# PE filler matmuls in the second layer's wide attention and expert blocks, with the top-k rank reduction and the Exp/Silu table loads reordered

A Trainium2 kernel in raw Bass, reviewed for correctness before it was run.

## The reference

~~~python
import numpy as np
import jax
import jax.numpy as jnp
def _softmax(x, axis=-1):
    return jax.nn.softmax(x, axis=axis)
def _gelu(x):
    return jax.nn.gelu(x, approximate=True)
def _silu(x):
    return jax.nn.silu(x)
def _sigmoid(x):
    return jax.nn.sigmoid(x)
def _layernorm(x, axis=-1, eps=1e-05):
    m = jnp.mean(x, axis=axis, keepdims=True)
    v = jnp.var(x, axis=axis, keepdims=True)
    return (x - m) / jnp.sqrt(v + eps)
def _scatter_add(tgt, idx, src, axis=0):
    return tgt.at[idx].add(src)
def _segment_sum(src, seg, n):
    return jax.ops.segment_sum(src, seg, n)
kernel_name = 'mk_adaln_d2_jaxref_r8_bf8220'
def setup_inputs(seed: int=0):
    np.random.seed(seed)
    _w = jnp.asarray
    def _L0_attn_setup():
        import jax, jax.numpy as jnp
        import numpy as np
        HIDDEN = 256
        HEADS = 16
        HEAD_DIM = HIDDEN // HEADS
        SCALE = 1.0 / np.sqrt(HEAD_DIM).astype(np.float32)
        key = jax.random.key(seed)
        k1, k2, k3, k4, k5 = jax.random.split(key, 5)
        B, QL = (8, 128)
        NB, BS = (32, 128)
        query = jax.random.normal(k1, (B, QL, HIDDEN), dtype=jnp.float32)
        kv_k = jax.random.normal(k2, (NB, BS, HIDDEN), dtype=jnp.float32)
        kv_v = jax.random.normal(k3, (NB, BS, HIDDEN), dtype=jnp.float32)
        Wq = jax.random.normal(k4, (HIDDEN, HIDDEN), dtype=jnp.float32) * (1.0 / np.sqrt(HIDDEN))
        Wo = jax.random.normal(k5, (HIDDEN, HIDDEN), dtype=jnp.float32) * (1.0 / np.sqrt(HIDDEN))
        return {'query': query, 'kv_k': kv_k, 'kv_v': kv_v, 'Wq': Wq, 'Wo': Wo}
    _L0_attn_in = _L0_attn_setup()
    def _L0_ffn_setup():
        import jax, jax.numpy as jnp
        import numpy as np
        B, S, D, E, FF, TOPK = (4, 256, 256, 8, 64, 2)
        key = jax.random.key(seed)
        k0, k1, k2, k3, k4 = jax.random.split(key, 5)
        x = jax.random.normal(k0, (B, S, D), dtype=jnp.float32)
        router_w = jax.random.normal(k1, (E, D), dtype=jnp.float32) * 0.02
        w1 = jax.random.normal(k2, (E, D, FF), dtype=jnp.float32) * 0.02
        w2 = jax.random.normal(k3, (E, FF, D), dtype=jnp.float32) * 0.02
        w3 = jax.random.normal(k4, (E, D, FF), dtype=jnp.float32) * 0.02
        return {'x': x, 'router_w': router_w, 'w1': w1, 'w2': w2, 'w3': w3}
    _L0_ffn_in = _L0_ffn_setup()
    _L0_c = _w((lambda *s: np.random.randn(*s).astype(np.float32) * 0.05)(1, 256))
    _L0_wmod = _w((lambda *s: np.random.randn(*s).astype(np.float32) * 0.05)(256, 6 * 256) * 256 ** (-0.5))
    def _L1_attn_setup():
        import jax, jax.numpy as jnp
        import numpy as np
        B, SQ, H = (2, 256, 256)
        NH = 16
        HN = H // NH
        key = jax.random.key(seed)
        ks = jax.random.split(key, 6)
        query = jax.random.normal(ks[0], (B, SQ, H), dtype=jnp.float32)
        k_in = jax.random.normal(ks[1], (B, SQ, H), dtype=jnp.float32)
        v_in = jax.random.normal(ks[2], (B, SQ, H), dtype=jnp.float32)
        Wqkv = jax.random.normal(ks[3], (3 * H, H), dtype=jnp.float32) * (1.0 / np.sqrt(H))
        Wproj = jax.random.normal(ks[4], (H, H), dtype=jnp.float32) * (1.0 / np.sqrt(H))
        bproj = jnp.zeros((H,), dtype=jnp.float32)
        return {'query': query, 'key': k_in, 'value': v_in, 'Wqkv': Wqkv, 'Wproj': Wproj, 'bproj': bproj}
    _L1_attn_in = _L1_attn_setup()
    def _L1_ffn_setup():
        import jax, jax.numpy as jnp
        import numpy as np
        B, S, D = (2, 256, 256)
        H, HD = (16, 128)
        E, K, I = (16, 6, 176)
        SI = 352
        EPS = 1e-06
        def rmsnorm(x, w):
            v = jnp.mean(jnp.square(x), axis=-1, keepdims=True)
            return x * jax.lax.rsqrt(v + EPS) * w
        key = jax.random.key(seed)
        ks = jax.random.split(key, 14)
        s = 0.02
        return {'hidden_states': jax.random.normal(ks[0], (B, S, D), jnp.float32), 'ln1_w': jnp.ones((D,), jnp.float32), 'ln2_w': jnp.ones((D,), jnp.float32), 'wq': jax.random.normal(ks[1], (D, H * HD), jnp.float32) * s, 'wk': jax.random.normal(ks[2], (D, H * HD), jnp.float32) * s, 'wv': jax.random.normal(ks[3], (D, H * HD), jnp.float32) * s, 'wo': jax.random.normal(ks[4], (H * HD, D), jnp.float32) * s, 'gate_w': jax.random.normal(ks[5], (E, D), jnp.float32) * s, 'eg_w': jax.random.normal(ks[6], (E, I, D), jnp.float32) * s, 'eu_w': jax.random.normal(ks[7], (E, I, D), jnp.float32) * s, 'ed_w': jax.random.normal(ks[8], (E, D, I), jnp.float32) * s, 'sg_w': jax.random.normal(ks[9], (SI, D), jnp.float32) * s, 'su_w': jax.random.normal(ks[10], (SI, D), jnp.float32) * s, 'sd_w': jax.random.normal(ks[11], (D, SI), jnp.float32) * s}
    _L1_ffn_in = _L1_ffn_setup()
    _L1_c = _w((lambda *s: np.random.randn(*s).astype(np.float32) * 0.05)(1, 256))
    _L1_wmod = _w((lambda *s: np.random.randn(*s).astype(np.float32) * 0.05)(256, 6 * 256) * 256 ** (-0.5))
    _d = {'L0_attn_query': _L0_attn_in['query'], 'L0_attn_kv_k': _L0_attn_in['kv_k'], 'L0_attn_kv_v': _L0_attn_in['kv_v'], 'L0_attn_Wq': _L0_attn_in['Wq'], 'L0_attn_Wo': _L0_attn_in['Wo'], 'L0_ffn_router_w': _L0_ffn_in['router_w'], 'L0_ffn_w1': _L0_ffn_in['w1'], 'L0_ffn_w2': _L0_ffn_in['w2'], 'L0_ffn_w3': _L0_ffn_in['w3'], 'L0_c': _L0_c, 'L0_wmod': _L0_wmod, 'L1_attn_key': _L1_attn_in['key'], 'L1_attn_value': _L1_attn_in['value'], 'L1_attn_Wqkv': _L1_attn_in['Wqkv'], 'L1_attn_Wproj': _L1_attn_in['Wproj'], 'L1_attn_bproj': _L1_attn_in['bproj'], 'L1_ffn_ln1_w': _L1_ffn_in['ln1_w'], 'L1_ffn_ln2_w': _L1_ffn_in['ln2_w'], 'L1_ffn_wq': _L1_ffn_in['wq'], 'L1_ffn_wk': _L1_ffn_in['wk'], 'L1_ffn_wv': _L1_ffn_in['wv'], 'L1_ffn_wo': _L1_ffn_in['wo'], 'L1_ffn_gate_w': _L1_ffn_in['gate_w'], 'L1_ffn_eg_w': _L1_ffn_in['eg_w'], 'L1_ffn_eu_w': _L1_ffn_in['eu_w'], 'L1_ffn_ed_w': _L1_ffn_in['ed_w'], 'L1_ffn_sg_w': _L1_ffn_in['sg_w'], 'L1_ffn_su_w': _L1_ffn_in['su_w'], 'L1_ffn_sd_w': _L1_ffn_in['sd_w'], 'L1_c': _L1_c, 'L1_wmod': _L1_wmod}
    _x0 = _d['L0_attn_query']
    _d['L0_attn_query'] = jax.random.normal(jax.random.fold_in(jax.random.key(seed), 1), (1, 1024, 256), dtype=_x0.dtype)
    del _x0
    return _d
def reference(L0_attn_query, L0_attn_kv_k, L0_attn_kv_v, L0_attn_Wq, L0_attn_Wo, L0_ffn_router_w, L0_ffn_w1, L0_ffn_w2, L0_ffn_w3, L0_c, L0_wmod, L1_attn_key, L1_attn_value, L1_attn_Wqkv, L1_attn_Wproj, L1_attn_bproj, L1_ffn_ln1_w, L1_ffn_ln2_w, L1_ffn_wq, L1_ffn_wk, L1_ffn_wv, L1_ffn_wo, L1_ffn_gate_w, L1_ffn_eg_w, L1_ffn_eu_w, L1_ffn_ed_w, L1_ffn_sg_w, L1_ffn_su_w, L1_ffn_sd_w, L1_c, L1_wmod):
    def _L0_attn_ref(query, kv_k, kv_v, Wq, Wo):
        import jax, jax.numpy as jnp
        import numpy as np
        HIDDEN = 256
        HEADS = 16
        HEAD_DIM = HIDDEN // HEADS
        SCALE = 1.0 / np.sqrt(HEAD_DIM).astype(np.float32)
        B, QL, _ = query.shape
        NB, BS, _ = kv_k.shape
        KV = NB * BS
        Q = (query @ Wq.T).reshape(B, QL, HEADS, HEAD_DIM)
        K = kv_k.reshape(KV, HEADS, HEAD_DIM)
        V = kv_v.reshape(KV, HEADS, HEAD_DIM)
        scores = jnp.einsum('bqhd,khd->bhqk', Q, K) * SCALE
        attn = jax.nn.softmax(scores, axis=-1)
        out = jnp.einsum('bhqk,khd->bqhd', attn, V).reshape(B, QL, HIDDEN)
        return out @ Wo.T
    def _L0_ffn_ref(x, router_w, w1, w2, w3):
        import jax, jax.numpy as jnp
        import numpy as np
        B, S, D, E, FF, TOPK = (4, 256, 256, 8, 64, 2)
        bsz, seq, dim = x.shape
        num_experts = router_w.shape[0]
        x_flat = x.reshape(-1, dim)
        expert_scores = x_flat @ router_w.T
        top_scores, selected = jax.lax.top_k(expert_scores, TOPK)
        top_scores = jax.nn.softmax(top_scores.astype(jnp.float32), axis=-1).astype(x.dtype)
        flat_expert_idx = selected.reshape(-1)
        num_tokens_per_expert = jnp.bincount(flat_expert_idx, length=num_experts)
        sorted_indices = jnp.argsort(flat_expert_idx, stable=True)
        scatter_indices = sorted_indices // TOPK
        x_gathered = x_flat[scatter_indices]
        scores_sorted = top_scores.reshape(-1)[sorted_indices]
        xb = x_gathered.astype(jnp.bfloat16)
        gs = num_tokens_per_expert.astype(jnp.int32)
        w1b = w1.astype(jnp.bfloat16)
        w2b = w2.astype(jnp.bfloat16)
        w3b = w3.astype(jnp.bfloat16)
        x1 = jax.lax.ragged_dot(xb, w1b, gs)
        x3 = jax.lax.ragged_dot(xb, w3b, gs)
        h = jax.nn.silu(x1) * x3
        routed = jax.lax.ragged_dot(h, w2b, gs).astype(x.dtype)
        weighted = routed * scores_sorted[:, None]
        out_flat = jnp.zeros_like(x_flat).at[scatter_indices].add(weighted)
        return out_flat.reshape(bsz, seq, dim)
    def _L1_attn_ref(query, key, value, Wqkv, Wproj, bproj):
        import jax, jax.numpy as jnp
        import numpy as np
        B, SQ, H = (2, 256, 256)
        NH = 16
        HN = H // NH
        b, sq, h = query.shape
        nh, hn = (NH, HN)
        norm = 1.0 / jnp.sqrt(jnp.asarray(hn, query.dtype))
        x = jnp.transpose(query, (1, 0, 2)).reshape(sq * b, h)
        mixed = x @ Wqkv.T
        mixed = mixed.reshape(sq, b, nh, 3, hn)
        q = mixed[..., 0, :]
        k = mixed[..., 1, :]
        v = mixed[..., 2, :]
        q = q.reshape(sq, b * nh, hn).transpose(1, 0, 2)
        k = k.reshape(sq, b * nh, hn).transpose(1, 0, 2)
        v = v.reshape(sq, b * nh, hn).transpose(1, 0, 2)
        attn = jnp.einsum('gqd,gkd->gqk', q, k) * norm
        attn = jax.nn.softmax(attn, axis=-1)
        ctx = jnp.einsum('gqk,gkd->gqd', attn, v)
        ctx = ctx.reshape(nh, b, sq, hn)
        ctx = jnp.transpose(ctx, (2, 1, 0, 3)).reshape(sq * b, h)
        out = ctx @ Wproj.T + bproj
        out = out.reshape(sq, b, h)
        return jnp.transpose(out, (1, 0, 2))
    def _L1_ffn_ref(hidden_states, ln1_w, ln2_w, wq, wk, wv, wo, gate_w, eg_w, eu_w, ed_w, sg_w, su_w, sd_w):
        import jax, jax.numpy as jnp
        import numpy as np
        B, S, D = (2, 256, 256)
        H, HD = (16, 128)
        E, K, I = (16, 6, 176)
        SI = 352
        EPS = 1e-06
        def rmsnorm(x, w):
            v = jnp.mean(jnp.square(x), axis=-1, keepdims=True)
            return x * jax.lax.rsqrt(v + EPS) * w
        b, s, d = hidden_states.shape
        x = hidden_states
        h = rmsnorm(x, ln1_w)
        q = (h @ wq).reshape(b, s, H, HD)
        k = (h @ wk).reshape(b, s, H, HD)
        v = (h @ wv).reshape(b, s, H, HD)
        scores = jnp.einsum('bqhd,bkhd->bhqk', q, k) / np.sqrt(HD).astype(np.float32)
        causal = jnp.tril(jnp.ones((s, s), bool))
        scores = jnp.where(causal, scores, jnp.float32(-1000000000.0))
        attn = jax.nn.softmax(scores, axis=-1)
        ao = jnp.einsum('bhqk,bkhd->bqhd', attn, v).reshape(b, s, H * HD) @ wo
        x = x + ao
        h = rmsnorm(x, ln2_w)
        t = h.reshape(-1, d)
        T = t.shape[0]
        logits = t @ gate_w.T
        probs = jax.nn.softmax(logits, axis=-1)
        topv, topi = jax.lax.top_k(probs, K)
        topv = topv / jnp.sum(topv, axis=-1, keepdims=True)
        cw = jnp.zeros((T, E), t.dtype).at[jnp.arange(T)[:, None], topi].add(topv)
        g = jnp.einsum('td,eid->eti', t, eg_w)
        u = jnp.einsum('td,eid->eti', t, eu_w)
        hh = jax.nn.silu(g) * u
        routed = jnp.einsum('eti,edi,te->td', hh, ed_w, cw)
        shared = jax.nn.silu(t @ sg_w.T) * (t @ su_w.T) @ sd_w.T
        out = x + (routed + shared).reshape(b, s, d)
        return out
    x = L0_attn_query
    mod = (_silu(L0_c) @ L0_wmod).reshape(L0_c.shape[0], 6, 1, -1)
    sa, ca, ga, sb, cb, gb = (mod[:, 0], mod[:, 1], mod[:, 2], mod[:, 3], mod[:, 4], mod[:, 5])
    ga = (2 * (ga >= 0) - 1) * jnp.maximum(jnp.abs(ga), 0.25)
    gb = (2 * (gb >= 0) - 1) * jnp.maximum(jnp.abs(gb), 0.25)
    h = _layernorm(x, axis=-1) * (1 + ca) + sa
    x = x + ga * _L0_attn_ref(h, L0_attn_kv_k, L0_attn_kv_v, L0_attn_Wq, L0_attn_Wo)
    h = _layernorm(x, axis=-1) * (1 + cb) + sb
    x = x + gb * _L0_ffn_ref(h, L0_ffn_router_w, L0_ffn_w1, L0_ffn_w2, L0_ffn_w3)
    mod = (_silu(L1_c) @ L1_wmod).reshape(L1_c.shape[0], 6, 1, -1)
    sa, ca, ga, sb, cb, gb = (mod[:, 0], mod[:, 1], mod[:, 2], mod[:, 3], mod[:, 4], mod[:, 5])
    ga = (2 * (ga >= 0) - 1) * jnp.maximum(jnp.abs(ga), 0.25)
    gb = (2 * (gb >= 0) - 1) * jnp.maximum(jnp.abs(gb), 0.25)
    h = _layernorm(x, axis=-1) * (1 + ca) + sa
    x = x + ga * _L1_attn_ref(h, L1_attn_key, L1_attn_value, L1_attn_Wqkv, L1_attn_Wproj, L1_attn_bproj)
    h = _layernorm(x, axis=-1) * (1 + cb) + sb
    x = x + gb * _L1_ffn_ref(h, L1_ffn_ln1_w, L1_ffn_ln2_w, L1_ffn_wq, L1_ffn_wk, L1_ffn_wv, L1_ffn_wo, L1_ffn_gate_w, L1_ffn_eg_w, L1_ffn_eu_w, L1_ffn_ed_w, L1_ffn_sg_w, L1_ffn_su_w, L1_ffn_sd_w)
    return x
_drawn_inputs = setup_inputs
def setup_inputs(seed=0):
    import zlib
    import numpy as np
    out = dict(_drawn_inputs(seed))
    spreads = {'L1_attn_bproj': (0.0, 1.699), 'L1_ffn_ln1_w': (1.0, 0.6), 'L1_ffn_ln2_w': (1.0, 0.6)}
    factors = {'L0_attn_kv_k': 8.0,
     'L0_attn_kv_v': 8.0,
     'L0_attn_Wq': 8.0,
     'L0_attn_Wo': 8.0,
     'L0_ffn_router_w': 8.0,
     'L0_ffn_w1': 8.0,
     'L0_ffn_w2': 8.0,
     'L0_ffn_w3': 8.0,
     'L0_c': 7.41,
     'L0_wmod': 7.815,
     'L1_attn_Wqkv': 2.789,
     'L1_attn_Wproj': 2.75,
     'L1_ffn_wq': 8.0,
     'L1_ffn_wk': 8.0,
     'L1_ffn_wv': 8.0,
     'L1_ffn_wo': 8.0,
     'L1_ffn_gate_w': 8.0,
     'L1_ffn_eg_w': 8.0,
     'L1_ffn_eu_w': 8.0,
     'L1_ffn_ed_w': 8.0,
     'L1_ffn_sg_w': 8.0,
     'L1_ffn_su_w': 8.0,
     'L1_ffn_sd_w': 8.0}
    for name, (base, spread) in spreads.items():
        noise = np.random.default_rng([zlib.crc32(name.encode()), seed]).standard_normal(out[name].shape)
        drawn = base * np.exp(spread * noise) if base else spread * noise
        out[name] = jnp.asarray(drawn.astype(out[name].dtype))
    for name, factor in factors.items():
        out[name] = (out[name] * factor).astype(out[name].dtype)
    return out
~~~

## The kernel before

This version passed the check below.

Parts that the change does not touch are left out, as marked.

~~~python
from contextlib import ExitStack
import numpy as np
import concourse.bass as bass
from concourse import mybir
F32 = mybir.dt.float32
BF16 = mybir.dt.bfloat16
F32R = mybir.dt.float32r
ALU = mybir.AluOpType
ACT = mybir.ActivationFunctionType
AX = mybir.AxisListType
P = 128
T = 1024
TT = T // P
D = 256
DC = D // P
H = 16
HD = 16
QH = 512
STRIP = 64
MROWS = 3
FIRST_ROW, LOW_K = 16, 32
TURN_ROWS = STRIP + MROWS
class Room:
# ... lines 24 to 26 left out
    def end(self):
        for s in self.cleared:
            self.nc.release_semaphore(s)
        numbers = [s.num for s in self.sems]
        self.nc.clear_and_free_semaphores(self.sems)
        self.cleared[:] = [self.nc.alloc_semaphore(name=f"{self.tag}_held{n}", num=n) for n in numbers]
    def sb(self, name, shape, dt=F32):
        return self.ctx.enter_context(self.nc.sbuf_tensor(f"{self.tag}_{name}", shape, dt))
    def sem(self, name):
        self.sems.append(self.nc.alloc_semaphore(name=f"{self.tag}_{name}"))
# ... lines 37 to 39 left out
CLEARED = []
# ... lines 41 to 47 left out
DIRECT = (H - 2, H - 1)
class Merge:
    PARTS = ((0, 8, 0), (8, DIRECT[0], 1))
    PIECES = ((0, 8), (8, 12), (12, DIRECT[0]))
    STEPS = 20
    PAIRS = 12
# ... lines 54 to 168 left out
    def select(self, dve):
        by_strip = self.ident[:, :].rearrange("p (g r) -> p r g", r=32)
        for n in range(2):
            dve.tensor_reduce(self.w_direct[:, n, D:D + 1], by_strip[:, HD:HD + 1, :], AX.X, ALU.add).then_inc(self.sel_ready, 1)
    def reciprocals(self, dve, n):
        rows = self.den_rows(n)
# ... lines 175 to 228 left out
class Attention:
# ... lines 230 to 388 left out
    def make_pick(self, dve):
# ... lines 390 to 393 left out
        for first in (FIRST_ROW, LOW_K):
            dve.tensor_copy(high[:, :, first:first + HD], one.broadcast_to([HD, 2, HD])).then_inc(self.pick_ready, 1)
        dve.tensor_copy(low[:, :, LOW_K + HD:STRIP], one.broadcast_to([HD, 2, HD])).then_inc(self.pick_ready, 1)
    def prepare(self, block):
        @block.gpsimd
# ... lines 399 to 403 left out
    def run(self, block, load_q, load_kr, q_loads, merge, projection, stats, front=None, weights=None, low_weights=None):
# ... lines 405 to 751 left out
        def _(dve):
            def first_pass_chunk(n):
# ... lines 754 to 763 left out
                dve.tensor_reduce(self.max_part[:, u % 2, qt, ch:ch + 1],
                                  psum[:, 2 * (n % 2):2 * (n % 2) + 2, :], AX.XY, ALU.max).then_inc(self.s1_free, 1)
                if c == steps - 1:
                    dve.wait_ge(self.s1_free, n + 1)
# ... lines 768 to 815 left out
        def _(act):
# ... lines 817 to 828 left out
            def load_table():
                act.wait_ge(self.zeros_ready, 1)
                act.activation(self.one[:, :], self.zeros[:, 0:1], ACT.Exp).then_inc(self.table_loaded, 1)
            def put_first_queries(half, bank):
                act.wait_ge(self.q_set, 1)
# ... lines 834 to 843 left out
            else:
# ... lines 845 to 854 left out
                projection.values(act)
            act.wait_ge(self.table_loaded, 1)
            put_row(0)
            for u in range(us):
                for j in range(nkt):
# ... lines 860 to 867 left out
                    act.activation(self.probs[:, p % self.pring, :], psum[:, self.bank_of(self.filling(j)), :],
                                   ACT.Exp).then_inc(self.exp_done, 1)
            if self.long:
                take_sums(us - 1)
            act.activation(self.one[:, :], self.zeros[:, 0:1], ACT.Sqrt).then_inc(self.table_loaded, 1)
            act.wait_ge(self.table_loaded, 2)
LN_EPS = 1e-5
RMS_EPS = 1e-6
class LowWeights:
    def __init__(self, nc, ctx, router_dram, gate_dram, up_dram, down_dram):
        def sb(name, shape, dt=F32):
            return ctx.enter_context(nc.sbuf_tensor(f"low_{name}", shape, dt))
# ... lines 880 to 912 left out
class Front:
    COL_BANK = 6
    ROWS = ((6, 0, 2, 5), (7, 0, 5, 5), (8, 0, 3, 7), (9, 0, 4, 7), (11, 1, 0, 6), (12, 1, 1, 6), (13, 1, 2, 4), (14, 1, 5, 4), (16, 1, 3, 7), (17, 1, 4, 7))
# ... lines 916 to 947 left out
    def register(self, block, attention, c_dram, wmod_dram, ident_dram, x_dram, extra_dram, extra, wq_dram):
# ... lines 949 to 995 left out
        def _(dve):
            done = [0]
            def step(ins, n=1):
                done[0] += n
                ins.then_inc(self.steps, 1)
                dve.wait_ge(self.steps, done[0])
            dve.memset(self.ones_bf[:, :], 1.0).then_inc(self.ones_ready, 1)
            dve.memset(self.ones[:, :], 1.0).then_inc(self.ones_ready, 1)
            dve.wait_ge(self.exp_ready, 1)
            dve.tensor_scalar(self.c_exp[:, :], self.c_exp[:, :], 1.0, None, ALU.add).then_inc(self.silu_steps, 1)
            dve.wait_ge(self.silu_steps, 1)
# ... lines 1007 to 1037 left out
        def _(act):
            act.wait_ge(self.c_loaded, 16)
            act.activation(self.c_exp[:, :], self.c[:, :], ACT.Exp, scale=-1.0).then_inc(self.exp_ready, 1)
            act.wait_ge(self.exp_ready, 1)
            act.wait_ge(self.ones_ready, 2)
            act.activation(self.root[:, :], self.ones[:, 0:1], ACT.Sqrt).then_inc(self.root_table, 1)
# ... lines 1044 to 1129 left out
def load_all(eng, loads, loaded):
    for dst, src in loads:
        eng.dma_start(dst, src).then_inc(loaded, 16)
    if loads:
        eng.wait_ge(loaded, 16 * len(loads))
def keep_busy(pe, psum, ident_bf, n, bank=7):
    for _ in range(n):
        pe.matmul(psum[:, bank, 0:P], ident_bf[:, :], ident_bf[:, :], start=True, stop=True)
# ... lines 1138 to 1283 left out
            dve.wait_ge(self.high_done, n + 1)
            dve.scalar_tensor_tensor(self.lows[i][:, c, cut], self.psum[:, 4 + n % 4, :], 0.25 if i == 0 else 1.0, self.highs[i][:, c, cut],
                                     ALU.mult, ALU.subtract).then_inc(self.low_done, 1)
def rank_experts(dve, scores, n_exp, s, above, rank, best, e, steps, done, less_ready):
    def step(ins):
        done[0] += 1
        ins.then_inc(steps, 1)
        dve.wait_ge(steps, done[0])
    step(dve.tensor_copy(s[:, :, :].rearrange("p t e -> p (t e)"), scores))
    step(dve.tensor_reduce(best[:, :], s[:, :, :], AX.X, ALU.max))
    dve.tensor_tensor(e[:, :, :], s[:, :, :], best[:, :].unsqueeze(2).broadcast_to([P, TT, n_exp]),
                      ALU.subtract).then_inc(less_ready, 1)
    for e_at in range(n_exp):
        for lo, hi, op in ((0, e_at, ALU.is_ge), (e_at, n_exp, ALU.is_gt)):
            if lo < hi:
                dve.tensor_tensor(above[:, :, e_at, lo:hi], s[:, :, lo:hi], s[:, :, e_at:e_at + 1].broadcast_to([P, TT, hi - lo]),
                                  op).then_inc(steps, 1)
                done[0] += 1
    dve.wait_ge(steps, done[0])
    step(dve.tensor_reduce(rank[:, :, :], above[:, :, :, :], AX.X, ALU.add))
def best_softmax(dve, n_exp, top, rank, e, total, steps, done, exp_ready, cw_ready):
    def step(ins):
        done[0] += 1
        ins.then_inc(steps, 1)
        dve.wait_ge(steps, done[0])
    step(dve.tensor_scalar(rank[:, :, :], rank[:, :, :], float(top), None, ALU.is_lt))
    dve.wait_ge(exp_ready, 1)
    step(dve.tensor_tensor(e[:, :, :], e[:, :, :], rank[:, :, :], ALU.mult))
    step(dve.tensor_reduce(total[:, :], e[:, :, :], AX.X, ALU.add))
    step(dve.reciprocal(total[:, :], total[:, :]))
    dve.tensor_tensor(e[:, :, :], e[:, :, :], total[:, :].unsqueeze(2).broadcast_to([P, TT, n_exp]),
                      ALU.mult).then_inc(cw_ready, 1)
def experts_low(nc, psum, h_t, h_bf, scale_col, bias_col, weights, ident, ident_bf, gate, x, stats):
    ff, hid, n_exp, top = 64, 512, 8, 2
    mt = hid // P
    with ExitStack() as ctx:
        normal = Normal(Room(nc, ctx, "n1", CLEARED))
        r = Room(nc, ctx, "low", CLEARED)
        s = r.sb("s", [P, TT, n_exp])
        above = r.sb("above", [P, TT, n_exp, n_exp])
        rank = r.sb("rank", [P, TT, n_exp])
        best = r.sb("best", [P, TT])
        e = r.sb("e", [P, TT, n_exp])
        total = r.sb("total", [P, TT])
        one = r.sb("one", [P, 2])
        w_router, w_bf, w2 = weights.router, weights.up, weights.down
        x1 = r.sb("x1", [P, 2, hid], BF16)
# ... lines 1331 to 1335 left out
        add = r.sb("add", [P, 2, 2 * D])
        s_full, steps, less_ready, exp_ready, cw_ready, one_set, table_loaded = (
            r.sem(n) for n in ("s_full", "steps", "less_ready", "exp_ready", "cw_ready", "one_set", "table_loaded"))
        full, x1_done, x3_done, silu_done = (r.sem(n) for n in ("full", "x1_done", "x3_done", "silu_done"))
        hid_done, hw_done, turned, hid_hi, hid_lo = (r.sem(n) for n in ("hid_done", "hw_done", "turned", "hid_hi", "hid_lo"))
# ... lines 1341 to 1350 left out
        def _(pe):
# ... lines 1352 to 1378 left out
            for t in range(TT):
                if t % 4 == 0:
                    normal.half_ready(pe, t // 4)
                for k in range(DC):
                    mm = pe.matmul(psum[:, 0, t * n_exp:(t + 1) * n_exp], h_t[:, k, t * P:(t + 1) * P], w_router[:, k, :],
                                   start=(k == 0), stop=(k == DC - 1))
            mm.then_inc(s_full, 1)
            up(0)
            up(1)
            keep_busy(pe, psum, ident_bf, 50)
            for t in range(TT + 1):
                if t < TT:
# ... lines 1391 to 1396 left out
        def _(act):
# ... lines 1398 to 1412 left out
            act.wait_ge(one_set, 1)
            act.activation(one[:, 1:2], one[:, 0:1], ACT.Exp).then_inc(table_loaded, 1)
            act.wait_ge(less_ready, 1)
            act.activation(e[:, :, :], e[:, :, :], ACT.Exp).then_inc(exp_ready, 1)
            take_hidden(0)
            silu(0)
            take_hidden(1)
            silu(1)
            for t in range(TT):
                high(t)
                if t + 2 < TT:
                    take_hidden(t + 2)
                    silu(t + 2)
            act.activation(one[:, 1:2], one[:, 0:1], ACT.Sqrt).then_inc(table_loaded, 1)
            act.wait_ge(table_loaded, 2)
        @block.vector
        def _(dve):
            def weigh(t):
# ... lines 1431 to 1436 left out
                dve.tensor_tensor(hid_w[:, t % 2, :].rearrange("p (e f) -> p e f", f=ff), hid_bf[:, t % 2, :].rearrange("p (e f) -> p e f", f=ff),
                                  e[:, t, :].unsqueeze(2).broadcast_to([P, n_exp, ff]), ALU.mult).then_inc(hw_done, 1)
            def low(t):
                dve.wait_ge(hid_hi, t + 1)
# ... lines 1441 to 1445 left out
                    dve.wait_ge(x_done, i - 1)
                dve.tensor_tensor(add[:, i % 2, :].rearrange("p (a n) -> p a n", n=D),
                                  psum[:, y_bank(i), :].rearrange("p (a n) -> p a n", n=D),
                                  gate.unsqueeze(1).broadcast_to([P, 2, D]), ALU.mult).then_inc(add_done, 1)
                dve.wait_ge(add_done, i + 1)
                dve.tensor_tensor(x[:, 2 * i:2 * i + 2, :], x[:, 2 * i:2 * i + 2, :],
                                  add[:, i % 2, :].rearrange("p (a n) -> p a n", n=D), ALU.add).then_inc(x_done, 1)
            def statistics(i):
                dve.wait_ge(x_done, i + 1)
                for t in (2 * i, 2 * i + 1):
                    dve.bn_stats(stats[:, t, :], x[:, t, :]).then_inc(stats_done, 1)
            dve.memset(one[:, 0:1], 0.0).then_inc(one_set, 1)
            for i in range(2):
                normal.half_ready(dve, i)
                dve.tensor_copy(h_bf[:, :, i * 512:(i + 1) * 512], h_t[:, :, i * 512:(i + 1) * 512]).then_inc(cast, 1)
            dve.wait_ge(s_full, 1)
            done = [0]
            rank_experts(dve, psum[:, 0, 0:TT * n_exp], n_exp, s, above, rank, best, e, steps, done, less_ready)
            best_softmax(dve, n_exp, top, rank, e, total, steps, done, exp_ready, cw_ready)
            dve.wait_ge(cw_ready, 1)
            for t in range(TT):
                weigh(t)
                if t > 0:
                    low(t - 1)
                if t >= 3 and t % 2 == 1:
                    add_pair((t - 3) // 2)
            low(TT - 1)
            for i in range(TT // 2 - 1):
                statistics(i)
            add_pair(TT // 2 - 1)
            statistics(TT // 2 - 1)
            dve.wait_ge(stats_done, TT)
            dve.wait_ge(cast, 2)
FH, FD = 16, 128
EXPERTS, TOP, HIDDEN = 16, 6, 176
SHARED = 2 * HIDDEN
UNITS = EXPERTS * HIDDEN + SHARED
UT = -(-UNITS // P)
PARTS = [(0, 0), (0, 1), (1, 0)]
FF_SCALE = 1.0 / float(np.sqrt(np.float32(FD)))
class WideWeights:
    def __init__(self, nc, ctx, qk_dram, wv_dram, wo_dram):
        def sb(name, shape, dt=F32):
            return ctx.enter_context(nc.sbuf_tensor(f"wide_{name}", shape, dt))
# ... lines 1490 to 1520 left out
def wide_attention(nc, psum, x, stats, scale_row, bias_row, scale_col, weights, mask_dram, ident, ident_bf, x2, rstd2, loads):
# ... lines 1522 to 1527 left out
    pieces = len(plan)
    slots = TT
    head_slots = 8
    iters = FH // 2
    wn = 2 * DC * FD
    with ExitStack() as ctx:
# ... lines 1534 to 1547 left out
        junk = r.sb("junk", [P, 2, D])
        one = r.sb("one", [P, 1])
        xn = probs[:, :, :].rearrange("p a n -> p (a n)").rearrange("p (t n) -> p t n", n=D)
        den = r.sb("den", [P, 2, TT])
# ... lines 1552 to 1567 left out
        def bank_pair(i):
            return psum[:, 2 * (i % 2):2 * (i % 2) + 2, :].rearrange("p a n -> p (a n)")
        def walk(eng, slot):
            many = 4 * slots
            for p in range(head_slots):
# ... lines 1573 to 1621 left out
        def _(pool):
# ... lines 1623 to 1634 left out
            def split_wo(it, h):
                split(it, h, 2, wo, h % 2, wo_in, D, wo_loaded, wo_hi, wo_lo,
                      (wo_full, it * slots + 4 * (h - 1)))
            for first, count in ((qk_hi, 2), (qk_lo, 2), (wv_hi, 1), (wv_lo, 1), (wo_hi, 2), (wo_lo, 2)):
                pool.sem_inc(first, count)
# ... lines 1640 to 1646 left out
        def _(pe):
# ... lines 1648 to 1669 left out
            def scores(it, h, i):
                par, n = h % 2, (i + 1) * P
                if 8 * h + i >= 2:
                    pe.wait_ge(exp_done, it * (2 * slots) + (slots * h + i - 1))
                if i == 0 or i == 4:
                    pe.wait_ge(proj_lo, it * pieces + max(pieces_to("q", h, i // 4), pieces_to("k", h, i // 4)))
# ... lines 1676 to 1680 left out
            def turn(it, h, i):
                pe.wait_ge(exp_done, it * (2 * slots) + (slots * h + i + 1))
                for part in range(turned_banks(i)):
                    if h > 0 or i > 4 * part:
                        pe.wait_ge(pt_lo, it * (2 * turned_head) + (turned_to(h, i - 1, part) if i > 4 * part else turned_to(h - 1, slots - 1, part)))
                    for j in range(4 * part, min(4 * part + 4, i + 1)):
                        mm = pe.transpose(psum[:, 4 + part, (j % 4) * P:(j % 4 + 1) * P],
                                          probs[:, i % 2, j * P:(j + 1) * P], ident[:, :])
                    mm.then_inc(turned, 1)
            def times_v(it, h, half):
                par = h % 2
                if h > 0 or half > 0:
                    pe.wait_ge(wo_taken, it * (2 * slots) + (slots * h + 4 * half))
                pe.wait_ge(pt_lo, it * (2 * turned_head) + turned_to(h, 4 * half + 3, half))
                pe.wait_ge(proj_lo, it * pieces + pieces_to("v", h, 1 + 2 * half))
# ... lines 1696 to 1700 left out
            def times_wo(it, h, pair):
# ... lines 1702 to 1704 left out
                else:
                    pe.wait_ge(wo_taken, it * (2 * slots) + (slots * h + 2 * pair))
                if pair == 0:
                    pe.wait_ge(wo_lo, it * 2 + (h + 1))
                for n in range(2):
                    at = (2 * (pair % 2) + n) * P
                    mm = product(psum[:, 7, n * D:(n + 1) * D], lambda a: ao[:, a, at:at + P], lambda b: wo[:, par, b, :], True, True)
                mm.then_inc(wo_full, 1)
            def slot(it, p, n):
                tile, piece, past, use = tile_of(p, n), piece_in(p, n), tile_of(p - 2, n), bank7(p, n)
                if tile:
                    scores(it, *tile)
                if use and use[1] == "av":
                    times_v(it, use[0], use[2])
                if piece:
                    project(it, *piece)
                if past:
                    turn(it, *past)
                if use and use[1] == "wo":
                    times_wo(it, use[0], use[2])
            keep_busy(pe, psum, ident_bf, 105)
            for t in range(TT):
                if t % 2 == 0:
                    pe.wait_ge(even_ready, t // 2 + 1)
                else:
                    pe.wait_ge(odd_ready, t // 2 + 1)
                for c in range(DC):
                    mm = pe.transpose(psum[:, 2 * c + t // 4, (t % 4) * P:(t % 4 + 1) * P], xn[:, t, c * P:(c + 1) * P], ident[:, :])
                mm.then_inc(turned_t, 1)
            keep_busy(pe, psum, ident_bf, 25)
            pe.wait_ge(t_lo, DC)
            for n, what in enumerate("qk"):
                project(0, n, what, 0, 0, 6 + n)
            pe.wait_ge(t_lo, 2 * DC)
            walk(pe, slot)
            keep_busy(pe, psum, ident_bf, 15, 4)
        def piece_of(what, h, at, part):
            if what == "v":
# ... lines 1743 to 1750 left out
        def _(act):
# ... lines 1752 to 1759 left out
            def slot(it, p, n):
                tile, piece, past, use = tile_of(p - 1, n), piece_in(p - 1, n), tile_of(p - 3, n), bank7(p - 1, n)
                if piece:
                    take_projection(it, *piece)
                if past:
                    take_turned(it, *past)
                if use and use[1] == "av":
                    act.wait_ge(av_full, it * 4 + (2 * use[0] + use[2] + 1))
                    act.activation(ao[:, 0, :], psum[:, 7, :], ACT.Copy).then_inc(ao_hi, 1)
                if tile:
                    h, i = tile
                    act.wait_ge(max_ready, it * (2 * slots) + (slots * h + i + 1))
                    act.activation(probs[:, i % 2, 0:(i + 1) * P], bank_pair(i)[:, 0:(i + 1) * P], ACT.Exp,
                                   bias=neg_max[:, i:i + 1], accum_out=den[:, h % 2, i:i + 1]).then_inc(exp_done, 1)
            act.wait_ge(var_ready, 1)
# ... lines 1775 to 1801 left out
            high(0)
            act.activation(one[:, :], zero[:, :], ACT.Exp).then_inc(table_loaded, 1)
            act.wait_ge(table_loaded, 1)
            high(1)
            for n, what in enumerate("qk"):
                take_projection(0, n, what, 0, 0, 6 + n)
            walk(act, slot)
            act.activation(one[:, :], zero[:, :], ACT.Sqrt).then_inc(last_table, 1)
            act.wait_ge(last_table, 1)
            for t in range(TT):
                act.wait_ge(wo_taken, (FH - 1) * slots + t + 1)
                if t >= 2:
                    act.wait_ge(last_squared, t - 1)
# ... lines 1815 to 1818 left out
        def _(dve):
# ... lines 1820 to 1823 left out
            def add_wo(it, h, pair):
                par = h % 2
                dve.wait_ge(wo_full, it * slots + (4 * h + pair + 1))
                if pair % 2 == 0:
                    dve.wait_ge(rec_done, it * 4 + (2 * h + pair // 2 + 1))
# ... lines 1829 to 1832 left out
            def invert(it, h, half):
                dve.wait_ge(exp_done, it * (2 * slots) + (slots * h + 4 * (half + 1)))
                cut = slice(4 * half, 4 * (half + 1))
                dve.reciprocal(rec[:, h % 2, cut], den[:, h % 2, cut]).then_inc(rec_done, 1)
# ... lines 1837 to 1840 left out
            def slot(it, p, n):
                tile, piece, past, use = tile_of(p - 1, n), piece_in(p - 1, n), tile_of(p - 3, n), bank7(p - 1, n)
                if tile:
                    h, i = tile
                    dve.wait_ge(sc_full, it * (2 * slots) + (slots * h + i + 1))
                    last = bank_pair(i)[:, i * P:(i + 1) * P]
                    dve.tensor_tensor(last, last, mask[:, :], ALU.add).then_inc(masked, 1)
                    dve.wait_ge(masked, it * (2 * slots) + (slots * h + i + 1))
                    dve.tensor_reduce(neg_max[:, i:i + 1], bank_pair(i)[:, 0:(i + 1) * P], AX.X, ALU.max,
                                      negate=True).then_inc(max_ready, 1)
# ... lines 1851 to 1854 left out
                if use and use[1] == "av":
                    dve.wait_ge(ao_hi, it * 4 + (2 * use[0] + use[2] + 1))
                    dve.tensor_tensor(ao[:, 1, :], psum[:, 7, :], ao[:, 0, :], ALU.subtract).then_inc(ao_lo, 1)
                    invert(it, use[0], use[2])
# ... lines 1859 to 1911 left out
def experts_high(nc, psum, x2, rstd, scale_col, h_t, w_router, gu_in, dn_in, gu_dram, down_dram, cw_dram, ident, ident_bf, gate, x, out_dram):
# ... lines 1913 to 1923 left out
    with ExitStack() as ctx:
# ... lines 1925 to 1953 left out
        cw_ready, cw_turned, cw_steps, cw_stored = (r.sem(n) for n in ("cw_ready", "cw_turned", "cw_steps", "cw_stored"))
        one_set, table_loaded = r.sem("one_set"), r.sem("table_loaded")
        block = r.block()
        def walk(eng, position, between):
            for k in range(head_pos):
                position(0, k)
                if k in between:
                    between[k]()
            with eng.Fori(0, iters) as it:
                for k in range(head_pos, head_pos + 4):
                    position(it, k)
            for k in range(head_pos + 4 * iters, n_pos):
                position(0, k)
        @block.sync
        def _(sp):
# ... lines 1969 to 1997 left out
        def _(pe):
            def down(it, k):
# ... lines 2000 to 2010 left out
                mm.then_inc(down_done, 1)
            def position(it, k):
                tile, half = place(k)
                par = tile % 2
# ... lines 2015 to 2026 left out
                    for c in range(DC):
                        for n, (a, b) in enumerate(PARTS):
                            at = (i * DC + c) * P
                            mm = pe.matmul(psum[:, 2 * (k % 2) + i, :], gu[:, par, a, at:at + P],
                                           t_parts[:, b, c, half * 512:(half + 1) * 512],
                                           start=(c == 0 and n == 0), stop=(c == DC - 1 and n == len(PARTS) - 1))
                mm.then_inc(gu_full, 1)
                if k == n_pos - 1:
                    down(it, k - 1)
                elif k >= lag:
                    down(it, k - lag)
                if k == n_pos - 2:
                    down(it, k - 1)
            def turn_weights():
                pe.wait_ge(cw_ready, 1)
                for t in range(TT):
                    mm = pe.transpose(psum[0:n_exp, 5 + 2 * (t // 4), (t % 4) * P:(t % 4 + 1) * P], e[:, t, :], ident[:, :])
                mm.then_inc(cw_turned, 1)
            keep_busy(pe, psum, ident_bf, 45, 0)
            for t in range(TT):
                if t % 2 == 0:
                    pe.wait_ge(even_ready, t // 2 + 1)
                else:
                    pe.wait_ge(odd_ready, t // 2 + 1)
                for c in range(DC):
                    mm = pe.transpose(psum[:, 4 + 2 * c + t // 4, (t % 4) * P:(t % 4 + 1) * P], xn[:, t, c * P:(c + 1) * P], ident[:, :])
                mm.then_inc(turned_t, 1)
            keep_busy(pe, psum, ident_bf, 12, 0)
            for half in range(2):
                pe.wait_ge(h_act, half + 1)
                pe.wait_ge(h_dve, half + 1)
                for t in range(4 * half, 4 * half + 4):
                    for k in range(DC):
                        mm = pe.matmul(psum[:, 3, t * n_exp:(t + 1) * n_exp], h_t[:, k, t * P:(t + 1) * P], w_router[:, k, :],
                                       start=(k == 0), stop=(k == DC - 1))
            mm.then_inc(s_full, 1)
            walk(pe, position, {2: turn_weights})
            def turn_results(half):
                pe.wait_ge(y_taken, DC * (half + 1))
                for t in range(4 * half, 4 * half + 4):
                    for c in range(DC):
                        mm = pe.transpose(psum[:, t // 2, (t % 2) * D + c * P:(t % 2) * D + (c + 1) * P],
                                          y_t[:, c, t * P:(t + 1) * P], ident[:, :])
                    mm.then_inc(y_turned, 1)
            turn_results(0)
            down(0, n_pos - 1)
            turn_results(1)
        @block.scalar
        def _(act):
            def split_gu(it, n):
                if n >= 1:
                    act.wait_ge(w_loaded[n % 2], it * 32 + 32 * ((n + 1) // 2))
                if n >= 2:
                    act.wait_ge(gu_full, it * 4 + (2 * n - 2))
# ... lines 2081 to 2085 left out
            def take_results(half):
                act.wait_ge(down_done, n_pos - 2 + 2 * half)
                for c in range(DC):
                    act.activation(y_t[:, c, half * 512:(half + 1) * 512], psum[:, 4 + 2 * c + half, :], ACT.Copy).then_inc(y_taken, 1)
            def position(it, k):
                act.wait_ge(gu_full, it * 4 + (k + 1))
                act.activation(silu[:, k % 2, :], psum[:, 2 * (k % 2), :], ACT.Silu).then_inc(silu_done, 1)
# ... lines 2093 to 2102 left out
                if k == n_pos - 2:
                    take_results(0)
            def silu_table(n):
                act.activation(one[:, 1:2], one[:, 0:1], ACT.Silu).then_inc(table_loaded, 1)
                act.wait_ge(table_loaded, n)
            def exponentials():
                act.wait_ge(less_ready, 1)
                act.activation(e[:, :, :], e[:, :, :], ACT.Exp).then_inc(exp_ready, 1)
                silu_table(2)
            for t in range(1, TT, 2):
                act.activation(xn[:, t, :], x2[:, t, :], ACT.Copy, scale=rstd[:, t:t + 1]).then_inc(odd_ready, 1)
            split_gu(0, 0)
            for half in range(2):
                act.wait_ge(turned_t, 4 * half + 4)
                act.activation(h_t[:, 0, half * 512:(half + 1) * 512], psum[:, 4 + half, :], ACT.Copy, scale=scale_col[:, 0:1]).then_inc(h_act, 1)
            for half in range(2):
                act.wait_ge(h_dve, half + 1)
                for c in range(DC):
                    act.activation(t_parts[:, 0, c, half * 512:(half + 1) * 512], psum[:, 4 + 2 * c + half, :], ACT.Copy,
                                   scale=scale_col[:, c:c + 1]).then_inc(t_hi, 1)
            split_dn(0, 0)
            act.wait_ge(one_set, 1)
            silu_table(1)
            walk(act, position, {0: exponentials})
            take_results(1)
        @block.gpsimd
        def _(pool):
            def split(it, n):
                par = n % 2
                pool.wait_ge(gu_hi, it * 2 + (n + 1))
                pool.tensor_tensor(gu[:, par, 1, :], gu_in[:, par, :], gu[:, par, 0, :], ALU.subtract).then_inc(gu_lo, 1)
                pool.wait_ge(dn_hi, it * 2 + (n + 1))
                pool.tensor_tensor(dn[:, par, 1, :], dn_in[:, par, :], dn[:, par, 0, :], ALU.subtract).then_inc(dn_lo, 1)
            pool.memset(cw_t[:, :], 1.0).then_inc(cw_steps, 1)
            pool.memset(one[:, 0:1], 0.0).then_inc(one_set, 1)
            def residual(i):
                tiles = slice(2 * i, 2 * i + 2)
                pool.tensor_tensor(x2[:, tiles, :], x2[:, tiles, :], gate.unsqueeze(1).broadcast_to([P, 2, D]), ALU.mult).then_inc(x2_gated, 1)
                pool.wait_ge(x2_gated, i + 1)
                pool.tensor_tensor(x[:, tiles, :], x[:, tiles, :], x2[:, tiles, :], ALU.add).then_inc(x2_added, 1)
            for n in range(3):
                split(0, n)
# ... lines 2145 to 2152 left out
        @block.vector
        def _(dve):
            def position(it, k):
                tile, half = place(k)
                par = tile % 2
                dve.wait_ge(silu_done, it * 4 + (k + 1))
                if k < free:
                    dve.tensor_tensor(hid[:, k % 2, :], silu[:, k % 2, :], psum[:, 2 * (k % 2) + 1, :], ALU.mult).then_inc(hid_done, 1)
                else:
                    dve.tensor_tensor(prod[:, k % 2, :], silu[:, k % 2, :], psum[:, 2 * (k % 2) + 1, :], ALU.mult).then_inc(prod_done, 1)
                    if half == 0:
                        dve.wait_ge(cw_loaded[par], it * 32 + 32 * (tile // 2))
                    dve.wait_ge(prod_done, it * 4 + (k + 1 - free))
                    dve.tensor_tensor(hid[:, k % 2, :], prod[:, k % 2, :], cw[:, par, half * 512:(half + 1) * 512], ALU.mult).then_inc(hid_done, 1)
                dve.wait_ge(hid_hi, it * 4 + (k + 1))
                dve.tensor_tensor(hid_parts[:, k % 4, 1, :], hid[:, k % 2, :], hid_parts[:, k % 4, 0, :], ALU.subtract).then_inc(hid_lo, 1)
            done = [0]
            def weights():
                best_softmax(dve, n_exp, top, rank, e, total, steps, done, exp_ready, cw_ready)
            def take_weights():
                dve.wait_ge(cw_turned, 1)
                dve.wait_ge(cw_steps, 1)
                for half in range(2):
                    dve.tensor_copy(cw_t[0:n_exp, half * 512:(half + 1) * 512], psum[0:n_exp, 5 + 2 * half, :]).then_inc(cw_steps, 1)
            for t in range(0, TT, 2):
                dve.tensor_scalar(xn[:, t, :], x2[:, t, :], rstd[:, t:t + 1], None, ALU.mult).then_inc(even_ready, 1)
            for half in range(2):
                dve.wait_ge(turned_t, 4 * half + 4)
                dve.tensor_scalar(h_t[:, 1, half * 512:(half + 1) * 512], psum[:, 6 + half, :], scale_col[:, 1:2], None, ALU.mult).then_inc(h_dve, 1)
            for half in range(2):
                for c in range(DC):
                    dve.wait_ge(t_hi, DC * half + c + 1)
                    cut = slice(half * 512, (half + 1) * 512)
                    dve.scalar_tensor_tensor(t_parts[:, 1, c, cut], psum[:, 4 + 2 * c + half, :], scale_col[:, c:c + 1], t_parts[:, 0, c, cut],
                                             ALU.mult, ALU.subtract).then_inc(t_lo, 1)
            dve.wait_ge(s_full, 1)
            rank_experts(dve, psum[:, 3, 0:TT * n_exp], n_exp, s, above, rank, best, e, steps, done, less_ready)
            walk(dve, position, {0: weights, 1: take_weights})
            dve.wait_ge(x2_added, TT // 2)
            for i in range(TT // 2):
# ... lines 2193 to 2198 left out
def adaln_two_layers(nc, i, out):
    CLEARED.clear()
    with ExitStack() as ctx:
        def sb(name, shape, dt=F32):
            return ctx.enter_context(nc.sbuf_tensor(name, shape, dt))
        def scratch(name, shape, dt=F32):
            return nc.dram_tensor(name, shape, dt, kind="Internal").ap()
        psum = ctx.enter_context(nc.psum_tensor("psum", [P, 8, 512], F32))
# ... lines 2207 to 2225 left out
        with ExitStack() as part:
            with ExitStack() as core:
                low_weights.semaphores(nc, core)
                attention = Attention(nc, core, psum, ident, ident_bf, "a0", nk0 // P, 3, o0, i["k0"], i["v0"])
                q_high = core.enter_context(nc.sbuf_tensor("q_high", [P, DC, T], F32R))
                q_low = core.enter_context(nc.sbuf_tensor("q_low", [P, DC, T], F32R))
# ... lines 2232 to 2235 left out
                wq = core.enter_context(nc.sbuf_tensor("wq", [P, DC, 1, D], F32))
# ... lines 2237 to 2241 left out
        with ExitStack() as part:
            h_bf = part.enter_context(nc.sbuf_tensor("h_bf", [P, DC, T], BF16))
            experts_low(nc, psum, h_t, h_bf, mod_col[:, 6:8], mod_col[:, 4:6], low_weights, ident, ident_bf, gates[:, 1, :], x, stats)
        low_part.close()
        with ExitStack() as part:
            weights = WideWeights(nc, part, i["wqk2"], i["wv2"], i["wo2"])
            with ExitStack() as core:
                weights.semaphores(nc, core)
                v_sb = core.enter_context(nc.sbuf_tensor("v_sb", [P, H, TT, HD], F32))
                attention = Attention(nc, core, psum, ident, ident_bf, "a1", T // P, 4, o1, v_sb=v_sb)
                q_high, q_low, k_high, k_low = (core.enter_context(nc.sbuf_tensor(f"{n}1", [P, DC, T], F32R))
# ... lines 2253 to 2258 left out
                with ExitStack() as front:
                    wqkv = front.enter_context(nc.sbuf_tensor("wqkv", [P, DC, 3, D], F32))
# ... lines 2261 to 2269 left out
            x2 = part.enter_context(nc.sbuf_tensor("x2", [P, TT, D], F32))
            rstd2 = part.enter_context(nc.sbuf_tensor("rstd2", [P, TT], F32))
            gu_in = part.enter_context(nc.sbuf_tensor("gu_in", [P, 2, 2 * DC * P], F32))
            dn_in = part.enter_context(nc.sbuf_tensor("dn_in", [P, 2, D], F32))
            w_router = part.enter_context(nc.sbuf_tensor("w_router1", [P, DC, EXPERTS], F32))
# ... lines 2275 to 2313 left out
def kernel(**inputs):
# ... lines 2315 to 2318 left out
    aps = {k: nc.dram_tensor(f"in_{k}", v.shape, mybir.dt.from_np(v.dtype), kind="ExternalInput").ap()
           for k, v in arrays.items()}
    out = nc.dram_tensor("out", (T, D), F32, kind="ExternalOutput").ap()
# ... lines 2322 to 2325 left out
~~~

## The change

The change trims idle time around the second layer's attention tail and the start of its expert block. Filler matmuls are placed before the output-projection products of the last slots and between the router products, so that the PE clock stays up, while the long filler run before the transposes is shortened. The rank reduction moves from `rank_experts` into `best_softmax`, so the vector engine can serve the first expert position sooner. The scalar engine loads the Exp table first, finishes the routing exponentials before the walk and then loads Silu once.

~~~diff
--- before.py
+++ after.py
@@ -1298,15 +1298,15 @@
             if lo < hi:
                 dve.tensor_tensor(above[:, :, e_at, lo:hi], s[:, :, lo:hi], s[:, :, e_at:e_at + 1].broadcast_to([P, TT, hi - lo]),
                                   op).then_inc(steps, 1)
                 done[0] += 1
-    dve.wait_ge(steps, done[0])
-    step(dve.tensor_reduce(rank[:, :, :], above[:, :, :, :], AX.X, ALU.add))
-def best_softmax(dve, n_exp, top, rank, e, total, steps, done, exp_ready, cw_ready):
+def best_softmax(dve, n_exp, top, above, rank, e, total, steps, done, exp_ready, cw_ready):
     def step(ins):
         done[0] += 1
         ins.then_inc(steps, 1)
         dve.wait_ge(steps, done[0])
+    dve.wait_ge(steps, done[0])
+    step(dve.tensor_reduce(rank[:, :, :], above[:, :, :, :], AX.X, ALU.add))
     step(dve.tensor_scalar(rank[:, :, :], rank[:, :, :], float(top), None, ALU.is_lt))
     dve.wait_ge(exp_ready, 1)
     step(dve.tensor_tensor(e[:, :, :], e[:, :, :], rank[:, :, :], ALU.mult))
     step(dve.tensor_reduce(total[:, :], e[:, :, :], AX.X, ALU.add))
@@ -1460,9 +1460,9 @@
                 dve.tensor_copy(h_bf[:, :, i * 512:(i + 1) * 512], h_t[:, :, i * 512:(i + 1) * 512]).then_inc(cast, 1)
             dve.wait_ge(s_full, 1)
             done = [0]
             rank_experts(dve, psum[:, 0, 0:TT * n_exp], n_exp, s, above, rank, best, e, steps, done, less_ready)
-            best_softmax(dve, n_exp, top, rank, e, total, steps, done, exp_ready, cw_ready)
+            best_softmax(dve, n_exp, top, above, rank, e, total, steps, done, exp_ready, cw_ready)
             dve.wait_ge(cw_ready, 1)
             for t in range(TT):
                 weigh(t)
                 if t > 0:
@@ -1720,8 +1720,10 @@
                     project(it, *piece)
                 if past:
                     turn(it, *past)
                 if use and use[1] == "wo":
+                    if p >= 2 * slots:
+                        keep_busy(pe, psum, ident_bf, (4, 4, 22, 16)[use[2]], 5)
                     times_wo(it, use[0], use[2])
             keep_busy(pe, psum, ident_bf, 105)
             for t in range(TT):
                 if t % 2 == 0:
@@ -2041,9 +2043,9 @@
                 pe.wait_ge(cw_ready, 1)
                 for t in range(TT):
                     mm = pe.transpose(psum[0:n_exp, 5 + 2 * (t // 4), (t % 4) * P:(t % 4 + 1) * P], e[:, t, :], ident[:, :])
                 mm.then_inc(cw_turned, 1)
-            keep_busy(pe, psum, ident_bf, 45, 0)
+            keep_busy(pe, psum, ident_bf, 18, 0)
             for t in range(TT):
                 if t % 2 == 0:
                     pe.wait_ge(even_ready, t // 2 + 1)
                 else:
@@ -2058,9 +2060,11 @@
                 for t in range(4 * half, 4 * half + 4):
                     for k in range(DC):
                         mm = pe.matmul(psum[:, 3, t * n_exp:(t + 1) * n_exp], h_t[:, k, t * P:(t + 1) * P], w_router[:, k, :],
                                        start=(k == 0), stop=(k == DC - 1))
-            mm.then_inc(s_full, 1)
+                    if t == TT - 1:
+                        mm.then_inc(s_full, 1)
+                    keep_busy(pe, psum, ident_bf, 2, 0)
             walk(pe, position, {2: turn_weights})
             def turn_results(half):
                 pe.wait_ge(y_taken, DC * (half + 1))
                 for t in range(4 * half, 4 * half + 4):
@@ -2121,10 +2125,12 @@
                     act.activation(t_parts[:, 0, c, half * 512:(half + 1) * 512], psum[:, 4 + 2 * c + half, :], ACT.Copy,
                                    scale=scale_col[:, c:c + 1]).then_inc(t_hi, 1)
             split_dn(0, 0)
             act.wait_ge(one_set, 1)
-            silu_table(1)
-            walk(act, position, {0: exponentials})
+            act.activation(one[:, 1:2], one[:, 0:1], ACT.Exp).then_inc(table_loaded, 1)
+            act.wait_ge(table_loaded, 1)
+            exponentials()
+            walk(act, position, {})
             take_results(1)
         @block.gpsimd
         def _(pool):
             def split(it, n):
@@ -2167,9 +2173,9 @@
                 dve.wait_ge(hid_hi, it * 4 + (k + 1))
                 dve.tensor_tensor(hid_parts[:, k % 4, 1, :], hid[:, k % 2, :], hid_parts[:, k % 4, 0, :], ALU.subtract).then_inc(hid_lo, 1)
             done = [0]
             def weights():
-                best_softmax(dve, n_exp, top, rank, e, total, steps, done, exp_ready, cw_ready)
+                best_softmax(dve, n_exp, top, above, rank, e, total, steps, done, exp_ready, cw_ready)
             def take_weights():
                 dve.wait_ge(cw_turned, 1)
                 dve.wait_ge(cw_steps, 1)
                 for half in range(2):
~~~

## The check

The check is the build for the chip, then a run in the instruction-level simulator with its race detector on. The run must end, and the outputs must be finite and agree with the reference within bounds. The ways it can end:

A. it passes
B. a data race: two accesses to the same memory (SBUF, PSUM or DRAM) that nothing orders, a PSUM bank conflict among them
C. a semaphore race: a wait that different increments can meet, or an increment or clear that is not ordered with a wait and can change what the wait sees
D. deadlock or hang: instructions wait on each other for ever, whether the build finds the cycle, the simulator stops, or the run times out
E. NaN or inf turns up in an output or on the way
F. wrong values: finite, but they differ from the reference by more than the check allows
G. a read of memory that was never written or still holds another tile's data, or an access out of bounds
H. the build refuses the kernel: no space, an operand or instruction that the hardware rules do not allow, or a check of the builder such as low-precision accumulation
I. the chip stops the program with an error

## The review, before the run

**Bank 5 in `wide_attention` (least trusted).** The new line is `keep_busy(pe, psum, ident_bf, (4, 4, 22, 16)[use[2]], 5)`. It writes columns 0:128 of PSUM bank 5. It sits after `turn(it, *past)` and before `times_wo`, so the waits inside `times_wo` do not protect it.

Bank 5 already has an owner. `turn` writes `psum[:, 4 + part, (j % 4) * P:(j % 4 + 1) * P]`, so for i >= 4 the blocks j = 4..i go to bank 5, and j = 4 takes exactly columns 0:128. `take_turned` on ACT waits for `turned` and then reads them. The `pt_lo` waits show a second consumer that must finish before the bank is reused. The waits that directly tell PE that the bank is free are those on `pt_lo`: in the next `turn`, or in `times_v` for half 1.

`bank7` is not shown, but the visible waits bound the schedule:
- With tile p = 8h + i, head 1's tile 3 is turned at p = 13, because `past` is `tile_of(p - 2, n)`.
- `times_v` for half 0 needs that tile's `pt_lo` and runs before `turn` within a slot, so it is at p >= 14.
- A slot has one bank-7 use, so pair 0 is at p >= 15 and pair 1 at p >= 16. The guard `p >= 2 * slots` therefore always admits pair 1.
- `times_v` for half 1 waits for `wo_taken` at `slots*h + 4`, so pairs 0 and 1 come before it in PE order.
- Tiles 6 and 7 of head 1 are turned at p = 16 and 17, also before that `times_v`.

Pair 1's filler thus runs after `turn(1, 6)` or `turn(1, 7)` has filled bank 5, and before any PE wait that shows the bank was read. At p = 16 the sequence is: transposes, `mm.then_inc(turned, 1)`, then four matmuls into the same columns while ACT is released to read them. Nothing orders the two. At p = 17 the only later wait, on `wo_taken`, still follows the filler.

The PSUM page of the Trainium skill says a TensorE write and a ScalarE or VectorE access to one bank and quadrant must be kept apart by software. Even without a detector, block j = 4 of the probabilities would become the identity. Pairs 2 and 3 are clean in the drain, because half 1's `times_v` has already waited for tile 7's `pt_lo`. If the loop body spans p = 8..23, as `head_slots = 8` suggests, the filler also fires on every trip.

**Router filler, bank 0.** The two matmuls per token tile write bank 0, while scores accumulate in bank 3. Bank 0 already took filler in this phase, and PE itself overwrites it at position 0. `s_full` is still incremented once, on the last router matmul. Safe.

**Scalar reorder.** `table_loaded` reaches 1 with the Exp load and 2 in `silu_table(2)`; both waits match. `less_ready` comes from `rank_experts`, which needs `s_full` and `t_hi`. The `t_hi` and `h_act` increments precede the new wait in ACT's order. No cycle found. `e` is still handed over by `less_ready` and then `exp_ready`.

**Rank reduction.** `done` still counts every `above` write, and `best_softmax` begins with `dve.wait_ge(steps, done[0])`. In the low block the calls are adjacent, so nothing changes. In the high block `above` now lives across position 0; no visible write touches it. Its allocation is not shown, which leaves a small risk of an alias.

**Bank 3 after the scores.** The score copy is still waited on by DVE, and PE's guard for position 1 is in unchanged code that is not shown.

**Shapes and numerics.** The filler uses `ident_bf` 128×128 into 128 fp32 columns, as before. No arithmetic is altered on purpose.

A 5%, B 86%, C 1%, D 2%, E 0.5%, F 4%, G 0.5%, H 0.5%, I 0.5%.

Forecast: B.

## The result

The version failed with a data race.

~~~text
PsumBankConflict: PSUM bank conflict (core 0): Activation READ(psum) and the earlier PE WRITE(psum) both use PSUM bank 5, partitions 0-31, and nothing orders them: the earlier instruction is PE instruction #6417 and engine Activation is only synchronized with PE instructions through #6413. Two engines may not access one 2048-byte PSUM bank within the same 32-partition quadrant at the same time, reads included and whether or not their bytes overlap (here partitions 0-127 on PE and 0-127 on Activation): the bank is one single-ported RAM per partition and the hardware does not arbitrate. On trn2 the NEFF runs to completion and NRT reports TRAINIUM_NC_ERROR_TYPE_PSUM_COLLISION (NRT_EXEC_COMPLETED_WITH_ERR, code 1004), a colliding read can return corrupted data and a colliding Activation or DVE write is mostly dropped; measured for every pairing of a PE write, an Activation read or write and a DVE read or write in one block, clean across quadrants and across banks. Order the two with a semaphore wait, or put them on different banks. (neuron-cc's scheduler fences such pairs, in a pass concourse does not run; Tile serializes the accesses to each PSUM bank.)
Prior Instruction I-16812 :  PE Matmult out=[dt.float32@psum_set+2560:[[4096, 128], [1, 128]]] in=[dt.bfloat16@ident_bf_set:[[128, 128], [1, 128]], dt.bfloat16@ident_bf_set:[[128, 128], [1, 128]]] start_tensor_calc=True stop_tensor_calc=True tile_size=(128, 128) tile_position=(0, 0) 
Current Instruction I-17714 : ACT Activation wait:S[wide_turned]>=R[Activation_tmp_17711] out=[dt.float32r@wide_p_t1_set+2304:[[8192, 128], [512, 3], [1, 128]]] in=[dt.float32@psum_set+2560:[[4096, 128], [1, 384]], 0, 1, 0] func=ActivationFunctionType.Copy  update:S[wide_pt_hi]++1
~~~

## The repair

A later version passed the same check. Against the failing version:

~~~diff
--- before.py
+++ after.py
@@ -1715,20 +1715,20 @@
                 if tile:
                     scores(it, *tile)
                 if use and use[1] == "av":
                     times_v(it, use[0], use[2])
                 if piece:
                     project(it, *piece)
                 if past:
                     turn(it, *past)
                 if use and use[1] == "wo":
-                    if p >= 2 * slots:
-                        keep_busy(pe, psum, ident_bf, (4, 4, 22, 16)[use[2]], 5)
+                    if n == 2 * slots and p >= n + 4:
+                        keep_busy(pe, psum, ident_bf, 22 if use[2] == 2 else 16, 4)
                     times_wo(it, use[0], use[2])
             keep_busy(pe, psum, ident_bf, 105)
             for t in range(TT):
                 if t % 2 == 0:
                     pe.wait_ge(even_ready, t // 2 + 1)
                 else:
                     pe.wait_ge(odd_ready, t // 2 + 1)
                 for c in range(DC):
                     mm = pe.transpose(psum[:, 2 * c + t // 4, (t % 4) * P:(t % 4 + 1) * P], xn[:, t, c * P:(c + 1) * P], ident[:, :])
~~~

## Why

The fault is in PE's `slot` inside `wide_attention`:

`if p >= 2 * slots:`
`keep_busy(pe, psum, ident_bf, (4, 4, 22, 16)[use[2]], 5)`

`keep_busy` writes `psum[:, bank, 0:P]` with `start=True` and has no wait. Bank 5 belongs to `turn`, which writes part 1 of a probability tile to `psum[:, 4 + part, ...]` and then does `mm.then_inc(turned, 1)`. That increment releases ACT to read the bank. The filler follows `turn(it, *past)` in the same slot, so it can overwrite the bank while ACT reads it.

The message fits this line by line.
- The PE write is at offset 2560 = 5 × 512, so bank 5, columns 0:128. Both its operands are `ident_bf`, which makes it a filler and not a transpose.
- The ACT read starts at 2560 and takes 384 columns, which is three blocks, j = 4, 5, 6. That is part 1 of tile i = 6. The output offset agrees: 2304 = 4 × 512 + 2 × 128, block 4 at column block 6 % 4 = 2.
- ACT is synchronized through PE #6413 and the write is #6417. A gap of four equals the filler count for pairs 0 and 1. #6413 fits the last transpose of that tile, with the four fillers right behind it.

By the review's count, `past` is `tile_of(p - 2, n)`, so tile 6 of head 1 is turned at p = 16, the first slot the guard admits. No PE wait lies between the transposes and the filler. The `wo_taken` wait in `times_wo` comes afterwards and concerns bank 7. Among the PE waits shown, those that directly tell that bank 5 was consumed are the ones on `pt_lo`, in a later `turn` or in `times_v` for half 1.

The repair changes three things: the guard becomes `n == 2 * slots and p >= n + 4`, the bank becomes 4, and the counts of 4 for pairs 0 and 1 go.

The guard is the cure. It asks for n = 16 and p >= 20. Then `tile_of(p - 2, n)` is past the last of 16 tiles, so no `turn` precedes the filler in its slot. Pairs 2 and 3 come after `times_v` for half 1, because they multiply its `ao`. That `times_v` waited for `turned_to(h, 4 * half + 3, half)`, which is tile 7, part 1, the last part turned for that head. Both bank 4 and bank 5 have been consumed by then. This is a real ordering, not a silenced check, and the later version passed.

Moving to bank 4 alone would not help (not run): part 0 of every tile goes through bank 4, tile 6 included. Keeping bank 5 under the new guard should also be clean by the same `pt_lo` wait (not run). With bank 4, a fixed bound p >= 20 that takes no account of n would not do (not run): if the loop body covers p up to 23, tiles i = 2 and 3 of the next head would be turned into bank 4 at p = 20 and 21, just ahead of any filler there.

The repair touches nothing else, so the moved rank reduction, the router fillers in bank 0, the shorter filler run and the new table order all stand unchanged in the passing version.

Not settled: `bank7`, `tile_of` and the end of `walk` are left out, so p = 16 and pair 1 rest on inference. The ACT wait takes its value from a register, which fits the `Fori` body, but the trip is not given. The run stopped at this report, so no wrong value was shown.

## On a chip

Yes, it can do harm. The PSUM page of the Trainium skill measured a TensorE write against a ScalarE read overlapping in one bank and quadrant: the run ends with status 1004 and the colliding reads mostly return wrong data. By the code, even without an exact overlap in time, a filler that lands before the read replaces transposed block j = 4 with the identity product.

## The review in hindsight

The forecast was right, in letter and in place. The deciding step was asking what tells PE that bank 5 is free, finding `pt_lo`, and seeing that the filler runs "before any PE wait that shows the bank was read". The slot count then gave tile 6 at p = 16 with "four matmuls into the same columns". The message shows tile 6's three blocks and a gap of four PE instructions.

The judgement that pairs 2 and 3 are clean in the drain fits the repair, which keeps the counts 22 and 16 there, though on bank 4; bank 5 under that guard was not run.

One statement is too strong: "block j = 4 of the probabilities would become the identity". ACT may read before the filler lands, so the value depends on timing, and the run showed none. The review saw that the filler could fire on every trip of the loop, but did not name the missing test on `n`, which is part of the repair.

## What to carry to other kernels

A filler matmul is a real PSUM write with `start=True`: before giving it a bank, list who writes and reads that bank in every slot and trip where its guard is true. Check that PE has already passed a wait proving that the other engines' last accesses to it are finished; a wait that follows the filler gives no cover. In a software pipeline shared by a loop body and a drain, a guard on the slot number alone may admit both, so test each against the tiles still in flight.
